# A change to a kernel

A Trainium2 kernel in raw Bass. Each change is traced through the code before it is run; then its result is given, and at the end why.

## The inputs

From the reference program:

~~~python
kernel_name = 'mk_decoder_postln_d1_seqx_r8_2ad802'
~~~

The reference program's inputs, by name, type and shape:

~~~text
x: float32 [32, 128, 128]
ctx_1024: float32 [32, 77, 128]
L0_attn_Wq: float32 [128, 128]
L0_attn_Wk: float32 [128, 128]
L0_attn_Wv: float32 [128, 128]
L0_attn_Wo: float32 [128, 128]
L0_attn_delta: float32 [128]
L0_attn_G1: float32 [128, 64]
L0_attn_G2: float32 [64, 128]
L0_attn_norm_w: float32 [128]
L0_xattn_Wq: float32 [128, 128]
L0_xattn_Wkv: float32 [16, 128]
L0_xattn_Wc: float32 [128, 128]
L0_ffn_router_w: float32 [128, 16]
L0_ffn_router_b: float32 [16]
L0_ffn_w1: float32 [16, 128, 256]
L0_ffn_b1: float32 [16, 256]
L0_ffn_w2: float32 [16, 256, 128]
L0_ffn_b2: float32 [16, 128]
~~~

## The kernel

This version passes the check below. Parts that the changes do not touch are left out, as marked.

~~~python
from contextlib import ExitStack
import concourse.bacc as _bacc
import concourse.mybir as _mybir
import numpy as np
from concourse.bass_utils import run_bass_kernel_spmd as _run
def build(nc, A, out):
    import concourse.bass as bass
    from concourse import mybir
    ALU = mybir.AluOpType
    ACT = mybir.ActivationFunctionType
    AX = mybir.AxisListType
    F32 = mybir.dt.float32
    U32 = mybir.dt.uint32
    F16 = mybir.dt.float16
    P = 128
    E = 128
    B = A["x"].shape[1]
    T = 128
    GB = 4
# ... lines 20 to 22 left out
    DH = E // H
# ... lines 24 to 31 left out
    with ExitStack() as ctx:
        def sb(name, shape, dt=F32):
            return ctx.enter_context(nc.sbuf_tensor(name, shape, dt))
        def sem(name):
            return ctx.enter_context(nc.semaphore(name))
        ps = ctx.enter_context(nc.psum_tensor("bank", [P, 8, 512], F32))
        banks = [ps[:, i, :] for i in range(8)]
        X = sb("X", [P, B, E])
# ... lines 40 to 47 left out
        ident = sb("ident", [P, P])
# ... lines 49 to 51 left out
        C = A["ctxT"].shape[2]
        NH = 16
        DX = E // NH
        QD = 4
        NQ = NH // QD
        KV = DX + 1
        cwq = sb("cwq", [P, E])
# ... lines 59 to 65 stand in the diff
        thr, mult = sb("thr", [P, 1]), sb("mult", [P, 1])
# ... lines 67 to 86 stand in the diff
        aT = sb("aT", [P, E])
        r2 = [sb(f"r2{p}", [P, E]) for p in range(2)]
        st2 = sb("st2", [P, 6])
# ... lines 90 to 96 stand in the diff
        NI = I // P
        N_TOK = B * T
        CAP = N_TOK + P
        LAST = NE * CAP
        NT = N_TOK * TOP // P + NE
# ... lines 102 to 105 left out
        QUAD = 4
# ... lines 107 to 111 left out
        WROW = I + NI * E + NI + E
        xs = nc.dram_tensor("xs", [LAST + P, ROW], F32).ap()
        ys = nc.dram_tensor("ys", [N_TOK * TOP, E], F32).ap()
        rw = sb("rw", [P, NE])
        rb = sb("rb", [P, NE])
        xrow = [sb(f"xrow{p}", [P, TOP, E + 4]) for p in range(4)]
        x2Tb = sb("x2Tb", [P, T])
# ... lines 119 to 131 stand in the diff
        gsum, grec = sb("gsum", [P, B]), sb("grec", [P, B])
        iotaE, baseE = sb("iotaE", [P, NE]), sb("baseE", [P, NE])
        upper16 = sb("upper16", [P, P], F16)
# ... lines 135 to 151 left out
        AT = [passing(f"AT{p}", [P, H, GB, T]) for p in range(2)]
# ... lines 153 to 164 left out
        FB = 2
        NF = B // FB
        YB = UNROLL
# ... lines 168 to 178 left out
        wall = expert_part("wall", [P, NE, WROW])
# ... lines 180 to 187 left out
        def s(name):
            if name not in S:
                S[name] = sem(name)
            return S[name]
        def pause(eng):
            eng.sem_inc(s("waits_over"), 1)
        block = ctx.enter_context(nc.Block())
        first_dma = {"wq": wq, "g1T": g1T, "g2": g2, "wv": wv}
        late_dma = {"wo": wo, "norm_w": norm_w}
        cross_dma = {"cwq": cwq, "cwqT": cwqT, "cwkvT": cwkvT, "cwcT": cwcT, "rw": rw, "rb": rb}
# ... lines 198 to 210 stand in the diff
        def weigh_rows(eng, f):
            y4 = yin[f % YB][:, :, :].rearrange("p c (k e) -> p c k e", k=TOP)
            share = gates[:, FB * f:FB * f + FB, :].unsqueeze(3).to_broadcast([P, FB, TOP, E])
            eng.wait_ge(s(f"rows_in{f % YB}"), 16 * (NT // UNROLL + 1 + f // YB) + 16)
            return eng.tensor_tensor(y4, y4, share, ALU.mult)
        def free(eng, name, n):
            if not (isinstance(n, int) and n < 1):
                eng.wait_ge(s(name), n)
# ... lines 219 to 228 left out
        def _(sp):
# ... lines 230 to 234 left out
            sp.dma_start(xTg[1][:, :], A["xT"][:, GC:2 * GC]).then_inc(s("xT_in1"), 16)
            for name, t in late_dma.items():
                sp.dma_start(t[:, :], A[name]).then_inc(s("late_in"), 16)
            sp.dma_start(X[:, :, :], A["x"]).then_inc(s("x_in"), 16)
            for name, t in cross_dma.items():
                sp.dma_start(t[:, :], A[name]).then_inc(s("cross_w_in"), 16)
# ... lines 241 to 274 stand in the diff
            sp.wait_ge(s("pads0"), 16 * (NE // 2 + 1))
            sp.wait_ge(s("pads1"), 16 * (NE // 2))
            for p in range(4):
                sp.wait_ge(s(f"scattered{p}"), 16 * TOP * (B // 4))
# ... lines 279 to 314 left out
        def _(pool):
            n = 0
            def done(ins):
                nonlocal n
                n += 1
                ins.then_inc(s("pool_setup"), 1)
                pool.wait_ge(s("pool_setup"), n)
            def keep(v, pattern, base, channel, fill=0.0, op=ALU.is_ge):
                done(pool.affine_select(out=v, in_=v, compare_op=op, fill=fill, base=base, pattern=pattern, channel_multiplier=channel))
# ... lines 324 to 346 left out
            def level_decay(g):
                free(pool, "decay_exp", 2 * g)
                for l, h in enumerate(HALVES):
# ... lines 350 to 352 left out
                    ins = pool.tensor_tensor(dlev[:, l, :].rearrange("p (n m) -> p n m", m=m), mids, anchor, ALU.subtract)
# ... lines 354 to 380 left out
            first_part_step(0)
            pool.wait_ge(s("decays"), 2 * 2)
# ... lines 383 to 394 stand in the diff
                keep(rows, [[DX, QD]], DX - 1, -1)
            done(pool.iota(iotaC[:, :], pattern=[[1, C]], base=0, channel_multiplier=0, allow_small_or_imprecise_dtypes=True))
            first_part_step(1)
            pool.wait_ge(s("decays"), 2 * 3)
            done(pool.memset(upper16[:, :], 1.0))
# ... lines 400 to 402 left out
            done(pool.iota(steps128[:, :], pattern=[[P, JT]], base=0, channel_multiplier=0, allow_small_or_imprecise_dtypes=True))
            done(pool.iota(tile_no[:, :], pattern=[[1, NL_]], base=0, channel_multiplier=0, allow_small_or_imprecise_dtypes=True))
            done(pool.memset(ones_e[:, :], 1.0))
            done(pool.memset(pad[:, 0:E], 0.0))
            done(pool.iota(pad[:, E:RW].bitcast(U32), pattern=[[1, 1]], base=NOWHERE, channel_multiplier=0))
# ... lines 408 to 439 stand in the diff
                pause(pool)
                for r in range(TOP):
                    pool.indirect_dma_start(words, bass.IndirectOffsetOnAxis(ap=slots[p][:, r:r + 1], axis=0),
                                            xrow[p][:, r, 0:RW], None).then_inc(s(f"scattered{p}"), 16)
# ... lines 444 to 451 stand in the diff
            scatter(0, B - 1)
            with pool.Fori(0, NT // UNROLL) as i:
# ... lines 454 to 462 left out
        def _(pe):
            psU, psQ, psG, psV = banks[0], banks[1], banks[2], banks[0]
            psN, psL = banks[3:5], {2: banks[5], 3: banks[6]}
            psO, psM, psY, psW = banks[7], banks[7], banks[7], banks[7]
            HP = [slice(h * DH, (h + 1) * DH) for h in range(H)]
# ... lines 468 to 475 left out
            def values1(g):
                pe.wait_ge(s("exps"), 2 * g + 1)
                for b in range(GB):
                    mm = pe.matmul(psV[:, b * E:(b + 1) * E], xTg[g % 2][:, b * T:(b + 1) * T], wv[:, :], start=True, stop=True)
                mm.then_inc(s("v_ps"), 1)
            def near_levels(g):
# ... lines 482 to 487 left out
                for n in range(2):
                    rows = slice(64 * n, 64 * n + 32)
                    for b in range(GB):
                        for h in range(H):
                            mm = pe.matmul(psN[h][rows, 256 + b * 32:256 + (b + 1) * 32], Lk[1][HP[h], b * T + 64 * n:b * T + 64 * n + 32],
# ... lines 493 to 511 left out
            def attended(g):
# ... lines 513 to 516 left out
                for b in range(GB):
                    for h in range(H):
                        mm = pe.matmul(psO[HP[h], b * T:(b + 1) * T], v[g % 2][:, b * E + h * DH:b * E + (h + 1) * DH], AT[g % 2][:, h, b, :], start=True, stop=True)
# ... lines 520 to 523 left out
            def project_out(g):
                pe.wait_ge(s("on_ready"), g + 1)
                for b in range(GB):
                    mm = pe.matmul(psY[:, b * E:(b + 1) * E], on[:, b * T:(b + 1) * T], won[:, :], start=True, stop=True)
# ... lines 528 to 537 left out
            for g in range(NG + 1):
# ... lines 539 to 551 left out
                    values1(g + 1)
                if g < NG:
# ... lines 554 to 597 stand in the diff
                pe.wait_ge(s("E_ready"), NQ * b + NQ)
                free(pe, "outT_ready", b)
                for j in range(2 * half, 2 * half + 2):
                    mm = pe.matmul(psV[32 * j:32 * j + 32, :], w9[p][:, :], Ex[p % 2][:, j, :], start=True, stop=True)
                if half:
                    mm.then_inc(s("V_ps"), 1)
# ... lines 604 to 611 stand in the diff
                pe.wait_ge(s("onehot_ready"), b + 1)
                pe.matmul(psD[:, c_n:c_n + C], ones16[:, :], onehot[p % 2][:, :], start=True, stop=True)
# ... lines 614 to 625 stand in the diff
                b, p = 4 * i + c, c % 4
                pe.wait_ge(s("at_ready"), b + 1)
                free(pe, "aT_ready", b)
                pe.transpose(psT[:, 0:E], at[p % 2][:, :], ident[:, :]).then_inc(s("aT_ps"), 1)
            def route_turn(i, c):
# ... lines 631 to 635 left out
                pe.transpose(psT[:, E:E + T], xrow[p][:, 0, 0:E], ident[:, :]).then_inc(s("x2T_ps"), 1)
            def step(i, c):
# ... lines 638 to 646 stand in the diff
                    values(i, c - 2, 1)
                if there(i, c):
                    greatest(i, c, 0)
                if there(i, c - 3):
                    turn(i, c - 3)
                if there(i, c - 1):
# ... lines 653 to 665 stand in the diff
                    logits(i, c - 1, 2)
                if there(i, c + 1):
# ... lines 668 to 683 left out
                if there(i, c - 4):
                    pe.wait_ge(s("x2T_ready"), t - 3)
                    last = pe.matmul(psD[:, c_lg:c_lg + NE], x2Tb[:, :], rw[:, :], start=True, stop=True)
                if last:
# ... lines 688 to 693 stand in the diff
            pe.matmul(psC[:, 0:NE], ones16[:, :], before[:, :], start=True, stop=True).then_inc(s("count_ps"), 1)
            psX, psH, psY3 = banks[0:2], banks[2:5], banks[5:8]
            pe.wait_ge(s("E_ready"), NQ * B)
# ... lines 697 to 702 left out
            def hidden(i, p):
# ... lines 704 to 707 left out
                for c in range(NI):
                    mm = pe.matmul(psH[p % 3][:, c * P:(c + 1) * P], wcur[p % QUAD][:, c * P:(c + 1) * P], xinT[p % 4][:, :], start=True, stop=True)
                mm.then_inc(s("hid_ps"), 1)
            def outputs(i, p):
                pe.wait_ge(s("hid_ready"), NI * (i + 1))
                pe.wait_ge(s("y_ready"), i + 1)
                for c in range(NI):
                    mm = pe.matmul(psY3[p % 3][:, 0:E], hid[p % 3][:, c, :], wcur[p % QUAD][:, I + c * E:I + (c + 1) * E], start=(c == 0), stop=(c == NI - 1))
# ... lines 716 to 725 left out
            def expert_sum(f):
# ... lines 727 to 731 left out
                for j in range(TOP):
                    mm = pe.matmul(banks[f % 4][:, 0:FB * E].rearrange("p (c e) -> p c e", c=FB), ident[:, :], yin[f % YB][:, :, j * E:(j + 1) * E],
# ... lines 734 to 741 left out
        def _(act):
# ... lines 743 to 796 left out
            def normal(g):
                act.wait_ge(s("norm_steps"), 4 * g + 4)
                for b in range(GB):
                    ins = act.activation(X[:, g * GB + b, :], r1[:, b * E:(b + 1) * E], ACT.Identity, scale=rs1[:, b:b + 1], bias=nm1[:, b:b + 1])
# ... lines 801 to 812 left out
            for g in range(NG + 1):
# ... lines 814 to 830 left out
                if g + 1 < NG:
# ... lines 832 to 838 stand in the diff
                free(act, "rs2_ready", b)
# ... lines 840 to 842 left out
            def front(i, c):
                b, p = 4 * i + c, c % 4
# ... lines 845 to 861 stand in the diff
                free(act, "V_ps", b - 1)
                act.activation(Ex[p % 2][:, j, :], psL2[j % 2][0:C, :], ACT.Exp).then_inc(s("E_ready"), 1)
# ... lines 864 to 868 left out
            def turned(i, c):
# ... lines 870 to 872 left out
                act.activation(aT[:, :], psT[:, 0:E], ACT.Copy).then_inc(s("aT_ready"), 1)
            def route(i, c):
# ... lines 875 to 877 left out
                act.activation(x2Tb[:, :], psT[:, E:E + T], ACT.Copy).then_inc(s("x2T_ready"), 1)
# ... lines 879 to 886 stand in the diff
                    values(i, c - 2)
                if there(i, c - 3):
# ... lines 889 to 898 stand in the diff
                    route(i, c - 4)
                if there(i, c - 1):
                    weights(i, c - 1, 3)
            steps(act, step)
# ... lines 903 to 948 left out
        def _(dve):
            psQ, psL, psO, psY = banks[1], {2: banks[5], 3: banks[6]}, banks[7], banks[7]
            HP = [slice(h * DH, (h + 1) * DH) for h in range(H)]
# ... lines 952 to 998 left out
            def level_take(g, l):
# ... lines 1000 to 1006 left out
                src = psL[l][:, :].rearrange("p (m n r) -> p m n r", n=nb, r=h)
# ... lines 1008 to 1010 left out
            def leaf_take(g):
# ... lines 1012 to 1014 left out
                src = ps[:, 3:5, :].rearrange("p d (b t) -> p (d b) t", t=T)
# ... lines 1016 to 1029 left out
            def moments(g):
                dve.wait_ge(s("norm_steps"), 4 * g + 1)
                for b in range(GB):
                    ins = dve.bn_stats(st1[:, b, :], r1[:, b * E:(b + 1) * E])
                ins.then_inc(s("norm_steps"), 1)
            def combined(g):
                dve.wait_ge(s("norm_steps"), 4 * g + 2)
                pause(dve)
                for b in range(GB):
                    ins = dve.bn_aggr(mv1[:, b, :], st1[:, b, :])
                ins.then_inc(s("norm_steps"), 1)
            def shift(g):
                dve.wait_ge(s("log_steps"), 4 * g + 4)
# ... lines 1043 to 1052 stand in the diff
            scan(0)
            query(0)
            dve.wait_ge(s("late_in"), 16 * len(late_dma))
            dve.tensor_scalar(won[:, :], wo[:, :], norm_w[:, 0:1], None, ALU.mult).then_inc(s("won_ready"), 1)
            dve.wait_ge(s("dve_setup"), dve_setup["zeros"])
            dve.wait_ge(s("pool_setup"), setup_steps["masks"])
            for g in range(NG + 1):
# ... lines 1060 to 1090 left out
                    shift(g - 1)
                if g + 1 < NG:
# ... lines 1093 to 1099 stand in the diff
            def normal(i, c):
                b, p, q = 4 * i + c, c % 4, i + c // 4
                dve.wait_ge(s("rs2_ready"), b + 1)
                if not (isinstance(q, int) and q < 1):
                    dve.wait_ge(s(f"x2_saved{p}"), 16 * q)
                    dve.wait_ge(s(f"scattered{p}"), 16 * TOP * q)
                dve.tensor_scalar(xrow[p][:, :, 0:E], r2[p % 2][:, :].unsqueeze(1).to_broadcast([P, TOP, E]), mv2[p % 2][:, 0:1], rs2[p % 2][:, 0:1],
                                  ALU.subtract, ALU.mult).then_inc(s("x2_ready"), 1)
                dve.tensor_copy(xrow[p][:, :, E:RW].bitcast(U32), results[:, bass.ds(b, 1), :].rearrange("p b k -> p k b")).then_inc(s("row_to"), 1)
# ... lines 1109 to 1155 stand in the diff
                    free(dve, "x2_ready", tail_n - 1)
                    xb = X[:, :, :].rearrange("p b e -> p (b e)")[:, bass.ds(tail_n * E, E)]
                    dve.tensor_tensor(r2[tail_p % 2][:, :], psD[:, c_y2:c_y2 + E], xb, ALU.add).then_inc(s("tail_steps"), 1)
                if value:
                    dve.wait_ge(s("rden_ready"), value_n + 1)
                    free(dve, "aT_ps", value_n - 1)
                    dve.tensor_tensor(at[value_p % 2][:, :].rearrange("p (j h d) -> p h j d", h=QD, d=DX), av[:, :, :, 0:DX],
                                      rden[:, :].rearrange("p (h j) -> p h j", h=QD).unsqueeze(3).to_broadcast([P, QD, NQ, DX]),
                                      ALU.mult).then_inc(s("at_ready"), 1)
                if following:
                    maxima(i, c + 1, 0)
                if place:
                    dve.wait_ge(s("before_ready"), place_n + 1)
# ... lines 1169 to 1177 stand in the diff
                if route:
                    dve.wait_ge(s("lgs_ready"), route_n + 1)
# ... lines 1180 to 1190 stand in the diff
                    dve.bn_aggr(mv2[tail_p % 2][:, :], st2[:, :]).then_inc(s("mv2_ready"), 1)
# ... lines 1192 to 1212 stand in the diff
                    maxima(i, c + 1, 2)
                if there(i, c - 3):
# ... lines 1215 to 1222 stand in the diff
            def then(ins):
                nonlocal chain
                chain += 1
                ins.then_inc(s("table_steps"), 1)
# ... lines 1227 to 1247 left out
            dve.wait_ge(s("top_saved"), B)
            dve.tensor_tensor(gates[:, :, :], topl[:, :, :], topl[:, :, 0:1].to_broadcast([P, B, TOP]), ALU.subtract).then_inc(s("gates0"), 1)
            dve.wait_ge(s("gates1"), 1)
            then(dve.tensor_reduce(gsum[:, :], gates[:, :, :], AX.X, ALU.add))
            then(dve.reciprocal(grec[:, :], gsum[:, :]))
# ... lines 1253 to 1259 stand in the diff
            def results_out(i, written, p):
                dve.wait_ge(s("result_ps"), i + 1)
# ... lines 1262 to 1287 left out
            def stats(f):
                dve.wait_ge(s("r3_ready"), f + 1)
                for c in range(FB):
                    ins = dve.bn_stats(st3[f % 2][:, c, :], r3[f % 4][:, c, :])
                ins.then_inc(s("st3_ready"), 1)
            def spread(f):
                dve.wait_ge(s("st3_ready"), f + 1)
                pause(dve)
                for c in range(FB):
                    ins = dve.bn_aggr(mv3[f % 4][:, c, :], st3[f % 2][:, c, :])
# ... lines 1298 to 1316 left out
    B, T, E = x.shape
# ... lines 1318 to 1332 left out
    B, T, E = np.asarray(inputs["x"]).shape
    nc = _bacc.Bacc("TRN2", target_bir_lowering=False, num_devices=1)
    A = {name: nc.dram_tensor(name + "_dram", a.shape, _mybir.dt.from_np(a.dtype), kind="ExternalInput").ap() for name, a in laid.items()}
# ... lines 1336 to 1340 left out
~~~

## The check

Each version is built for the chip and then run in the instruction-level simulator with its race detector on. The run must end, and the outputs must be finite and agree with the reference within bounds. A version can fail by a data race, a semaphore race, a deadlock, NaN or inf, wrong values, a read of memory that it has not written, or a refusal by the build. The simulator fills memory that was never written with NaN and refuses most reads of bytes that still belong to an earlier tile. The race detector takes semaphore waits and drains, with what follows from them, as order. Queue order serves between TensorE's matmuls and transposes, except in the row-tile case below; on another engine it does not order a compute instruction's write after an earlier compute instruction's read, whatever the distance. It also counts as data races, when nothing orders them, two engines on one PSUM bank and 32-partition quadrant, reads included; two matmuls from different row tiles of one tiling mode into one bank and quadrant; and two Pool instructions in which different Q7 cores both read or both write the same 16 partitions, the cores being counted from each operand's start partition. A wait on an engine's compute instruction covers its earlier compute instructions. Most reads of SBUF or PSUM bytes last written under another tensor's name are refused, padding included.

## Change 1, to the kernel above

~~~diff
--- before.py
+++ after.py
@@ -59,7 +59,6 @@
         cwqT = sb("cwqT", [P, E])
         cwkvT = sb("cwkvT", [P, 2 * DX])
         cwcT = sb("cwcT", [P, E])
-        wqs = sb("wqs", [P, NQ, 3, QD * DX])
         wks = sb("wks", [P, P // DX, DX])
         ident16, ones16 = sb("ident16", [P, P], F16), sb("ones16", [P, P], F16)
         iotaC = sb("iotaC", [P, C])
@@ -67,20 +66,21 @@
         bmask = sb("bmask", [P, QD], F16)
         x1s = [sb(f"x1s{p}", [P, E]) for p in range(4)]
         ctxs = [sb(f"ctxs{p}", [P, C]) for p in range(4)]
-        FW = E + 2 * C
+        FW = E + C
+        c_k, c_v = FW, FW + C
         Fs = [sb(f"Fs{p}", [P, FW]) for p in range(4)]
         mv9 = [sb(f"mv9{p}", [C, KV]) for p in range(4)]
         qs = [sb(f"qs{p}", [P, NQ, T], F16) for p in range(4)]
         top8 = sb("top8", [P, 8])
         idx8 = sb("idx8", [P, 8], U32)
-        idxf = sb("idxf", [P, 1])
+        qhl = [sb(f"qhl{p}", [P, 2, T], F16) for p in range(2)]
+        qtrip = nc.dram_tensor("qtrip", [4, 2, P, T], F16).ap()
         onehot = [sb(f"onehot{p}", [P, C], F16) for p in range(2)]
-        src = [sb(f"src{p}", [P, C], F16) for p in range(2)]
+        src = [sb(f"src{p}", [P, C], F16) for p in range(4)]
         bd = [sb(f"bd{p}", [P, QD, C], F16) for p in range(4)]
         w9 = [sb(f"w9{p}", [C, 32]) for p in range(4)]
-        picks = sb("picks", [P, NQ, KV])
         outT = sb("outT", [P, QD * T])
-        mx16 = [sb(f"mx16{p}", [P, NH], F16) for p in range(2)]
+        mx16 = [sb(f"mx16{p}", [P, NQ, 1 + QD], F16) for p in range(2)]
         Ex = [sb(f"Ex{p}", [C, NQ, QD * T]) for p in range(2)]
         rden = sb("rden", [P, NH])
         at = [sb(f"at{p}", [P, E]) for p in range(2)]
@@ -90,7 +90,8 @@
         mv2 = [sb(f"mv2{p}", [P, 2]) for p in range(2)]
         ln2 = sb("ln2", [P, 1])
         rs2 = [sb(f"rs2{p}", [P, 1]) for p in range(2)]
-        c_av, c_y2, c_s, c_n, c_n1, c_lg, c_rk = 0, 144, 272, 352, 430, 432, 448
+        MASK, TOPS = 96, 96 + 1 + QD
+        c_y2, c_s, c_n, c_n1, c_lg, c_rk = 0, 128, 208, 288, 290, 306
         NE = A["rw"].shape[1]
         TOP = 4
         I = A["w1"].shape[2]
@@ -119,13 +120,11 @@
         lgs = sb("lgs", [P, NE])
         rtop = sb("rtop", [P, 8])
         ridx = sb("ridx", [P, 8], U32)
-        topi = sb("topi", [P, TOP])
         onehots = sb("onehots", [P, TOP, NE])
         slotsel = sb("slotsel", [P, TOP, NE])
         chosen = sb("chosen", [P, NE], F16)
         before = sb("before", [P, NE], F16)
         slot_e = sb("slot_e", [P, NE])
-        slotf = sb("slotf", [P, TOP])
         slots = [sb(f"slots{p}", [P, TOP], U32) for p in range(4)]
         results = sb("results", [P, B, TOP], U32)
         topl, gates = (sb(n, [P, B, TOP]) for n in ("topl", "gates"))
@@ -198,13 +197,13 @@
         MASKED = -30000.0
         SCALE = float(1.0 / np.sqrt(np.float32(DX)))
         FIRST, FULL, REST = -3, 9, B - 3
-        def steps(eng, step):
+        def steps(eng, step, rest=REST):
             for c in range(FIRST, FULL):
                 step(0, c)
-            with eng.Fori(0, (REST - FULL) // 4) as i:
+            with eng.Fori(0, (rest - FULL) // 4) as i:
                 for d in range(4):
                     step(i, FULL + d)
-            for c in range(REST, B + 5):
+            for c in range(rest, B + 5):
                 step(0, c)
         def there(i, c):
             return not isinstance(i, int) or 0 <= c < B
@@ -241,34 +240,53 @@
             for g in range(2, NG):
                 sp.wait_ge(s("v_ps"), g - 1)
                 sp.dma_start(xTg[g % 2][:, :], A["xT"][:, g * GC:(g + 1) * GC]).then_inc(s(f"xT_in{g % 2}"), 16)
+            Xf = X[:, :, :].rearrange("p b e -> p (b e)")
             def fetch(b, p):
-                sp.dma_start(x1s[p][:, :], X[:, :, :].rearrange("p b e -> p (b e)")[:, bass.ds(b * E, E)]).then_inc(s(f"cross_in{p}"), 16)
+                sp.dma_start(x1s[p][:, :], Xf[:, bass.ds(b * E, E)]).then_inc(s(f"cross_in{p}"), 16)
                 sp.dma_start(ctxs[p][:, :], A["ctxT"].rearrange("b p c -> p b c")[:, bass.ds(b, 1), :]).then_inc(s(f"cross_in{p}"), 16)
-            def refetch(b, p):
+            def refetch(i, c):
+                b, p = 4 * i + c, c % 4
                 sp.wait_ge(s("F_ps"), b + 1)
                 pause(sp)
                 fetch(b + 4, p)
-            def save(b, p):
+            def save(i, c):
+                b, p = 4 * i + c, c % 4
                 sp.wait_ge(s("x2_ready"), b + 1)
                 pause(sp)
-                sp.dma_start(X[:, :, :].rearrange("p b e -> p (b e)")[:, bass.ds(b * E, E)], xrow[p][:, 0, 0:E]).then_inc(s(f"x2_saved{p}"), 16)
+                sp.dma_start(Xf[:, bass.ds(b * E, E)], xrow[p][:, 0, 0:E]).then_inc(s(f"x2_saved{p}"), 16)
+            def query_trip(i, c):
+                b, p = 4 * i + c, c % 4
+                sp.wait_ge(s("qlo_ready"), b + 1)
+                free(sp, "L2_ps", NQ * (b - 3))
+                pause(sp)
+                sp.dma_start(qtrip[p].rearrange("k p t -> p k t"), qhl[p % 2][:, :, :]).then_inc(s("q_out"), 16)
+                sp.wait_ge(s("q_out"), 16 * b + 16)
+                pause(sp)
+                for r, kind in enumerate((0, 0, 1)):
+                    sp.dma_start(qs[p][32 * r:32 * r + 32, :, :], qtrip[p, kind].rearrange("(j q) t -> q j t", j=NQ)).then_inc(s(f"q_in{p}"), 16)
+            w1v, w2v = A["w1"].rearrange("e p i -> p e i"), A["w2"].rearrange("e (c p) d -> c p e d", p=P)
+            wall_parts = [(slice(0, I), w1v)] + [(slice(I + n * E, I + (n + 1) * E), w2v[n]) for n in range(NI)]
+            def expert_weights(n):
+                cols, view = wall_parts[n // 4]
+                e = slice(n % 4 * NE // 4, (n % 4 + 1) * NE // 4)
+                sp.dma_start(wall[:, e, cols], view[:, e, :]).then_inc(s("wall_in"), 16)
+            WALL_DMAS = 4 * (1 + NI)
             sp.wait_ge(s("x1_ready"), 1)
             for b in range(GB):
                 fetch(b, b)
             sp.wait_ge(s("x1_ready"), NG)
-            sp.dma_start(wall[:, :, 0:I], A["w1"].rearrange("e p i -> p e i")).then_inc(s("wall_in"), 16)
-            for c in range(NI):
-                sp.dma_start(wall[:, :, I + c * E:I + (c + 1) * E], A["w2"].rearrange("e (c p) d -> c p e d", p=P)[c]).then_inc(s("wall_in"), 16)
             sp.dma_start(wall[:, :, 2 * I:2 * I + NI], A["b1T"]).then_inc(s("wall_in"), 16)
             sp.dma_start(wall[:, :, 2 * I + NI:WROW], A["b2rep"]).then_inc(s("wall_in"), 16)
-            for b in range(8):
-                refetch(b, b % 4)
-            with sp.Fori(0, B // 4 - 3) as i:
-                for p in range(4):
-                    refetch(4 * i + 8 + p, p)
-                    save(4 * i + p, p)
-            for b in range(B - 12, B):
-                save(b, b % 4)
+            def step(i, c):
+                if there(i, c + 1):
+                    query_trip(i, c + 1)
+                if there(i, c + 3) and there(i, c + 7):
+                    refetch(i, c + 3)
+                if there(i, c - 4):
+                    save(i, c - 4)
+                if isinstance(i, int) and 0 <= c - FIRST < WALL_DMAS:
+                    expert_weights(c - FIRST)
+            steps(sp, step, REST - 4)
             sp.wait_ge(s("table_steps"), PAD_STEPS)
             pad_rows(sp, 0)
             sp.dma_start(xs[LAST:LAST + P, 0:RW], pad[:, :]).then_inc(s("pads0"), 16)
@@ -383,12 +401,13 @@
             done(pool.memset(ones16[:, :], 1.0))
             done(pool.memset(ident16[:, :], 0.0))
             keep(ident16[:, :], [[-1, P]], 0, 1, fill=1.0, op=ALU.not_equal)
-            done(pool.memset(thr[:, :], 0.5))
-            done(pool.memset(thr[96:96 + QD, :], 1e9))
-            done(pool.memset(mult[:, :], MASKED / (P - 96 - QD)))
-            done(pool.memset(mult[96:96 + QD, :], -1.0))
+            done(pool.memset(thr[:, :], 1e9))
+            done(pool.memset(thr[MASK:MASK + 1, :], 0.5))
+            done(pool.memset(mult[:, :], -1.0))
+            done(pool.memset(mult[MASK:MASK + 1, :], MASKED))
             done(pool.memset(bmask[:, :], 1.0))
-            keep(bmask[96:96 + QD, :], [[-1, QD]], 0, 1, op=ALU.is_equal)
+            keep(bmask[MASK:P, :], [[-1, QD]], -1, 1, op=ALU.is_equal)
+            done(pool.memset(bmask[MASK:MASK + 1, :], 1.0))
             for blk in range(3):
                 rows = bmask[32 * blk:32 * blk + 32, :]
                 keep(rows, [[-DX, QD]], 0, 1)
@@ -408,32 +427,23 @@
             done(pool.iota(iotaE[:, :], pattern=[[1, NE]], base=0, channel_multiplier=0, allow_small_or_imprecise_dtypes=True))
             first_part_step(2)
             pool.wait_ge(s("decays"), 2 * 4)
+            for p in range(2):
+                done(pool.memset(mx16[p][:, :, 0:1], 1.0))
             for p in range(4):
-                done(pool.memset(qs[p][96:128, :, :], 1.0))
+                done(pool.memset(src[p][MASK:P, :], 0.0))
                 done(pool.memset(mv9[p][:, DX:KV], 1.0))
                 done(pool.memset(w9[p][:, :], 0.0))
-            done(pool.memset(picks[:, :, :], 0.0))
-            keep(picks[:, :, :], [[-32, NQ], [-1, KV]], 0, 1, fill=1.0, op=ALU.not_equal)
             setup_steps["cross"] = n
             for g in range(3, NG):
                 first_part_step(g)
             words = xs.rearrange("n w -> (n w)").unsqueeze(1)
-            def key_halves(i, c):
-                b, p = 4 * i + c, c % 4
-                mk = Fs[p][:, E + C:E + 2 * C]
-                pool.wait_ge(s("F_ready"), b + 1)
-                free(pool, "bd_ready", b - 1)
-                pause(pool)
-                pool.tensor_copy(src[p % 2][0:96, :], mk[0:96, :]).then_inc(s("src_steps"), 1)
-                pool.wait_ge(s("src_steps"), 2 * b + 1)
-                pool.tensor_tensor(src[p % 2][0:32, :], mk[0:32, :], src[p % 2][0:32, :], ALU.subtract).then_inc(s("src_steps"), 1)
             def keys(i, c):
                 b, p = 4 * i + c, c % 4
-                pool.wait_ge(s("src_steps"), 2 * b + 2)
+                pool.wait_ge(s("klo_ready"), b + 1)
                 pool.wait_ge(s("aux_ready"), b + 1)
                 free(pool, "L2_ps", NQ * (b - 3))
-                pool.tensor_tensor(bd[p][:, :, :], src[p % 2][:, :].unsqueeze(1).to_broadcast([P, QD, C]),
-                                   bmask[:, :].unsqueeze(2).to_broadcast([P, QD, C]), ALU.mult).then_inc(s("bd_ready"), 1)
+                pool.tensor_tensor(bd[p][0:TOPS, :, :], src[p][0:TOPS, :].unsqueeze(1).to_broadcast([TOPS, QD, C]),
+                                   bmask[0:TOPS, :].unsqueeze(2).to_broadcast([TOPS, QD, C]), ALU.mult).then_inc(s("bd_ready"), 1)
             def scatter(i, c):
                 b, p = 4 * i + c, c % 4
                 pool.wait_ge(s("slots_ready"), b + 1)
@@ -444,8 +454,6 @@
             def step(i, c):
                 if there(i, c + 1):
                     keys(i, c + 1)
-                if there(i, c + 2):
-                    key_halves(i, c + 2)
                 if there(i, c - 6):
                     scatter(i, c - 6)
             steps(pool, step)
@@ -554,44 +562,43 @@
                     near_levels(g)
                 if g >= 1:
                     project_out(g - 1)
-            psF, psQx, psD, psL1, psV, psL2, psT = banks[0], banks[1], banks[2], banks[3], banks[4], banks[5:7], banks[7]
+            psF, psQx, psB, psD, psL1, psV, psL2, psT = banks[0], banks[0][:, 384:512], banks[1], banks[2], banks[3], banks[4], banks[5:7], banks[7]
             pe.wait_ge(s("pool_setup"), setup_steps["cross"])
-            pe.wait_ge(s("wqs_ready"), 2)
+            pe.wait_ge(s("wks_ready"), 1)
             pe.wait_ge(s("x1_ready"), NG)
             def front(i, c):
                 b, p = 4 * i + c, c % 4
                 pe.wait_ge(s(f"cross_in{p}"), 32 * (i + c // 4) + 32)
-                free(pe, "F_ready", b)
+                free(pe, "klo_ready", b)
+                free(pe, "qlo_ready", b - 1)
                 pe.transpose(psF[:, 0:E], x1s[p][:, :], ident[:, :])
                 pe.matmul(psF[:, E:E + C], cwq[:, :], ctxs[p][:, :], start=True, stop=True)
-                pe.matmul(psF[:, E + C:E + 2 * C], wks[:, :, :].rearrange("p r d -> p (r d)"), ctxs[p][:, :], start=True, stop=True)
-                pe.matmul(psF[0:C, FW:FW + DX], ctxs[p][:, :], cwkvT[:, DX:2 * DX], start=True, stop=True).then_inc(s("F_ps"), 1)
+                pe.matmul(psF[:, c_k:c_k + C], wks[:, :, :].rearrange("p r d -> p (r d)"), ctxs[p][:, :], start=True, stop=True)
+                pe.matmul(psF[0:C, c_v:c_v + DX], ctxs[p][:, :], cwkvT[:, DX:2 * DX], start=True, stop=True).then_inc(s("F_ps"), 1)
             def queries(i, c):
                 b, p = 4 * i + c, c % 4
-                pe.wait_ge(s("F_ready"), b + 1)
-                free(pe, "qlo_ready", b)
-                for j in range(NQ):
-                    mm = pe.matmul(psQx[0:96, j * T:(j + 1) * T], wqs[:, j, :, :].rearrange("p r d -> p (r d)"), Fs[p][:, 0:E], start=True, stop=True)
-                mm.then_inc(s("Qx_ps"), 1)
+                if there(i, c + 1):
+                    pe.wait_ge(s("klo_ready"), b + 2)
+                pe.matmul(psQx, cwqT[:, :], Fs[p][:, 0:E], start=True, stop=True).then_inc(s("Qx_ps"), 1)
             def greatest(i, c, j):
                 b, p = 4 * i + c, c % 4
                 pe.wait_ge(s("bd_ready"), b + 1)
-                pe.wait_ge(s("qlo_ready"), b + 1)
+                pe.wait_ge(s(f"q_in{p}"), 48 * (i + c // 4) + 48)
                 free(pe, "mx_ready", NQ * b + j)
-                pe.matmul(psL1[:, 0:QD * C], qs[p][:, j, :], bd[p][:, :, :].rearrange("p h c -> p (h c)"), start=True, stop=True).then_inc(s("L1_ps"), 1)
+                pe.matmul(psL1[:, 0:QD * C], qs[p][0:MASK + 1, j, :], bd[p][0:MASK + 1, :, :].rearrange("p h c -> p (h c)"), start=True, stop=True).then_inc(s("L1_ps"), 1)
             def maxrows(i, c):
                 b, p = 4 * i + c, c % 4
                 pe.wait_ge(s("mx_ready"), NQ * b + NQ)
                 free(pe, "E_ready", NQ * b - 1)
                 for j in range(NQ):
-                    mm = pe.matmul(psL2[0][96:96 + QD, j * T:(j + 1) * T], mx16[p % 2][:, QD * j:QD * j + QD], ident16[:, :], start=True, stop=True)
+                    mm = pe.matmul(psL2[0][MASK:TOPS, j * T:(j + 1) * T], mx16[p % 2][:, j, :], ident16[:, :], start=True, stop=True)
                 mm.then_inc(s("M_ps"), 1)
             def logits(i, c, j):
                 b, p = 4 * i + c, c % 4
                 pe.wait_ge(s("qmax_ready"), b + 1)
                 free(pe, "E_ready", NQ * b + j - 1)
                 for h in range(QD):
-                    mm = pe.matmul(psL2[j % 2][0:C, h * T:(h + 1) * T], bd[p][:, h, :], qs[p][:, j, :], start=True, stop=True)
+                    mm = pe.matmul(psL2[j % 2][0:C, h * T:(h + 1) * T], bd[p][0:TOPS, h, :], qs[p][0:TOPS, j, :], start=True, stop=True)
                 mm.then_inc(s("L2_ps"), 1)
             def values(i, c, half):
                 b, p = 4 * i + c, c % 4
@@ -604,8 +611,9 @@
             def back(i, c):
                 b = 4 * i + c
                 pe.wait_ge(s("outT_ready"), b + 1)
+                free(pe, "at_ready", b)
                 for h in range(QD):
-                    mm = pe.matmul(psD[:, c_av + h * NQ * KV:c_av + (h + 1) * NQ * KV], outT[:, h * T:(h + 1) * T], picks[:, :, :].rearrange("p j v -> p (j v)"), start=True, stop=True)
+                    mm = pe.transpose(psB[:, h * P:(h + 1) * P], outT[:, h * T:(h + 1) * T], ident[:, :])
                 return mm
             def selection(i, c):
                 b, p = 4 * i + c, c % 4
@@ -614,12 +622,10 @@
                 return pe.matmul(psD[0:C, c_n1:c_n1 + 1], onehot[p % 2][:, :], ones16[:, 0:1], start=True, stop=True)
             def bank_left(i, c):
                 t = 4 * i + c
-                if there(i, c - 2):
-                    pe.wait_ge(s("at_ready"), t - 1)
-                elif there(i, c - 3):
+                if there(i, c - 3):
                     pe.wait_ge(s("tail_steps"), 2 * (t - 3) + 1)
                 elif there(i, c + 2):
-                    pe.wait_ge(s("select_steps"), 3 * (t + 2) + 2)
+                    pe.wait_ge(s("select_steps"), 2 * (t + 2) + 2)
                 elif there(i, c - 5):
                     pe.wait_ge(s("slot_e_ready"), t - 4)
             def turn(i, c):
@@ -638,9 +644,6 @@
                 t = 4 * i + c
                 if there(i, c - 1):
                     maxrows(i, c - 1)
-                if there(i, c + 3):
-                    front(i, c + 3)
-                if there(i, c - 1):
                     logits(i, c - 1, 0)
                 if there(i, c - 2):
                     values(i, c - 2, 0)
@@ -653,13 +656,14 @@
                     logits(i, c - 1, 1)
                 if there(i, c):
                     greatest(i, c, 1)
+                if there(i, c + 3):
+                    front(i, c + 3)
                 last = None
                 bank_left(i, c - 1)
                 if there(i, c + 2):
                     pe.wait_ge(s("F_ready"), t + 3)
                     p = (c + 2) % 4
                     last = pe.matmul(psD[:, c_s:c_s + C], Fs[p][:, 0:E], Fs[p][:, E:E + C], start=True, stop=True)
-                    queries(i, c + 2)
                 if there(i, c):
                     greatest(i, c, 2)
                 if there(i, c - 1):
@@ -688,6 +692,8 @@
                     last.then_inc(s("bank_ps"), 1)
                 else:
                     pe.sem_inc(s("bank_ps"), 1)
+                if there(i, c + 2):
+                    queries(i, c + 2)
             steps(pe, step)
             psC = banks[0]
             pe.wait_ge(s("before_ready"), B + 1)
@@ -832,7 +838,7 @@
                     level_exp(g + 1)
                 if g >= 1:
                     normal(g - 1)
-            psF, psQx, psV, psL2, psT = banks[0], banks[1], banks[4], banks[5:7], banks[7]
+            psF, psQx, psV, psL2, psT = banks[0], banks[0][:, 384:512], banks[4], banks[5:7], banks[7]
             def scales(i, c):
                 b, p = 4 * i + c, c % 4
                 act.wait_ge(s("mv2_ready"), b + 1)
@@ -845,17 +851,20 @@
                 act.wait_ge(s("F_ps"), b + 1)
                 free(act, "bd_ready", b - 3)
                 free(act, "bank_ps", b - 4)
-                act.activation(mv9[p][:, 0:DX], psF[0:C, FW:FW + DX], ACT.Copy)
+                act.activation(mv9[p][:, 0:DX], psF[0:C, c_v:c_v + DX], ACT.Copy)
+                act.activation(src[p][0:MASK, :], psF[0:MASK, c_k:c_k + C], ACT.Copy)
                 act.activation(Fs[p][:, :], psF[:, 0:FW], ACT.Copy).then_inc(s("F_ready"), 1)
             def queries(i, c):
                 b, p = 4 * i + c, c % 4
                 act.wait_ge(s("Qx_ps"), b + 1)
+                if not (isinstance(i, int) and b < 2):
+                    act.wait_ge(s(f"q_in{(c - 2) % 4}"), 48 * (i + (c - 2) // 4) + 48)
+                act.activation(qhl[p % 2][:, 0, :], psQx, ACT.Copy).then_inc(s("qhi_ready"), 1)
+            def maxrows(i, c):
+                b, p = 4 * i + c, c % 4
+                act.wait_ge(s("M_ps"), b + 1)
                 free(act, "L2_ps", NQ * (b - 3))
-                act.activation(qs[p][0:96, :, :].rearrange("p j t -> p (j t)"), psQx[0:96, :], ACT.Copy).then_inc(s("qhi_ready"), 1)
-            def maxrows(i, c):
-                b, p = 4 * i + c, c % 4
-                act.wait_ge(s("M_ps"), b + 1)
-                act.activation(qs[p][96:96 + QD, :, :].rearrange("p j t -> p (j t)"), psL2[0][96:96 + QD, :], ACT.Copy).then_inc(s("qmax_ready"), 1)
+                act.activation(qs[p][MASK:TOPS, :, :].rearrange("p j t -> p (j t)"), psL2[0][MASK:TOPS, :], ACT.Copy).then_inc(s("qmax_ready"), 1)
             def weights(i, c, j):
                 b, p = 4 * i + c, c % 4
                 act.wait_ge(s("L2_ps"), NQ * b + j + 1)
@@ -879,8 +888,8 @@
             def step(i, c):
                 if there(i, c - 1):
                     maxrows(i, c - 1)
-                if there(i, c + 3):
-                    front(i, c + 3)
+                if there(i, c + 1):
+                    queries(i, c + 1)
                 if there(i, c - 1):
                     weights(i, c - 1, 0)
                 if there(i, c - 2):
@@ -889,10 +898,10 @@
                     turned(i, c - 3)
                 if there(i, c - 1):
                     weights(i, c - 1, 1)
+                if there(i, c + 3):
+                    front(i, c + 3)
                 if there(i, c - 4):
                     scales(i, c - 4)
-                if there(i, c + 2):
-                    queries(i, c + 2)
                 if there(i, c - 1):
                     weights(i, c - 1, 2)
                 if there(i, c - 4):
@@ -1043,10 +1052,7 @@
                 dve.scalar_tensor_tensor(nm1[:, :], mv1[:, :, 0], -1.0, rs1[:, :], ALU.mult, ALU.mult).then_inc(s("norm_steps"), 1)
             def cross_weights():
                 dve.wait_ge(s("cross_w_in"), 16 * len(cross_dma))
-                for r in range(3):
-                    ins = dve.tensor_copy(wqs[:, :, r, :], cwqT[:, :].rearrange("p (j d) -> p j d", j=NQ))
-                ins.then_inc(s("wqs_ready"), 1)
-                dve.tensor_scalar(wks[:, :, :], cwkvT[:, 0:DX].unsqueeze(1).to_broadcast([P, P // DX, DX]), SCALE, None, ALU.mult).then_inc(s("wqs_ready"), 1)
+                dve.tensor_scalar(wks[:, :, :], cwkvT[:, 0:DX].unsqueeze(1).to_broadcast([P, P // DX, DX]), SCALE, None, ALU.mult).then_inc(s("wks_ready"), 1)
             cap_forget(0)
             cap_query(0)
             dve.wait_ge(s("dve_setup"), 2)
@@ -1093,7 +1099,7 @@
                     query(g + 1)
                 if g == 0:
                     cross_weights()
-            psQx, psD, psL1 = banks[1], banks[2], banks[3]
+            psF, psQx, psB, psD, psL1 = banks[0], banks[0][:, 384:512], banks[1], banks[2], banks[3]
             dve.wait_ge(s("pool_setup"), setup_steps["cross"])
             dve.tensor_scalar(baseE[:, :], capE[:, :], float(ROW), None, ALU.mult).then_inc(s("baseE_ready"), 1)
             dve.wait_ge(s("baseE_ready"), 1)
@@ -1109,47 +1115,52 @@
             def queries(i, c):
                 b, p = 4 * i + c, c % 4
                 dve.wait_ge(s("qhi_ready"), b + 1)
-                dve.memset(qs[p][96:96 + QD, :, :], 0.0)
-                lo = qs[p][64:96, :, :].rearrange("p j t -> p (j t)")
-                dve.tensor_tensor(lo, psQx[64:96, :], lo, ALU.subtract).then_inc(s("qlo_ready"), 1)
+                dve.tensor_tensor(qhl[p % 2][:, 1, :], psQx, qhl[p % 2][:, 0, :], ALU.subtract).then_inc(s("qlo_ready"), 1)
+            def key_rest(i, c):
+                b, p = 4 * i + c, c % 4
+                dve.wait_ge(s("F_ready"), b + 1)
+                dve.tensor_tensor(src[p][0:32, :], psF[0:32, c_k:c_k + C], src[p][0:32, :], ALU.subtract).then_inc(s("klo_ready"), 1)
             def maxima(i, c, j):
                 b, p = 4 * i + c, c % 4
                 dve.wait_ge(s("L1_ps"), NQ * b + j + 1)
                 if j == 0:
                     free(dve, "M_ps", b - 1)
-                dve.tensor_reduce(mx16[p % 2][:, QD * j:QD * j + QD], psL1[:, 0:QD * C].rearrange("p (h c) -> p h c", c=C), AX.X, ALU.max).then_inc(s("mx_ready"), 1)
+                dve.tensor_reduce(mx16[p % 2][:, j, 1:1 + QD], psL1[:, 0:QD * C].rearrange("p (h c) -> p h c", c=C), AX.X, ALU.max).then_inc(s("mx_ready"), 1)
             def step(i, c):
                 t = 4 * i + c
                 following = there(i, c + 1)
+                if there(i, c + 1):
+                    queries(i, c + 1)
                 dve.wait_ge(s("bank_ps"), t - FIRST + 1)
                 pause(dve)
+                if there(i, c + 3):
+                    key_rest(i, c + 3)
                 select, select_n, select_p = there(i, c + 2), t + 2, (c + 2) % 4
                 count, count_n, count_p = there(i, c + 1), t + 1, (c + 1) % 4
                 value, value_n, value_p = there(i, c - 2), t - 2, (c - 2) % 4
                 tail, tail_n, tail_p = there(i, c - 3), t - 3, (c - 3) % 4
                 route, route_n = there(i, c - 4), t - 4
                 place, place_n, place_p = there(i, c - 5), t - 5, (c - 5) % 4
-                av = psD[:, c_av:c_av + NH * KV].rearrange("p (h j v) -> p h j v", h=QD, v=KV)
+                av = psB[:, :].rearrange("p (h j v) -> p h j v", h=QD, j=NQ)
                 scores = psD[:, c_s:c_s + C]
                 if count:
-                    free(dve, "bd_ready", count_n - 1)
-                    dve.tensor_scalar(src[count_p % 2][96:128, :], psD[96:128, c_n:c_n + C], thr[96:128, 0:1], mult[96:128, 0:1], ALU.is_le, ALU.mult)
+                    dve.tensor_scalar(src[count_p][MASK:TOPS, :], psD[MASK:TOPS, c_n:c_n + C], thr[MASK:TOPS, 0:1], mult[MASK:TOPS, 0:1], ALU.is_le, ALU.mult)
                     dve.tensor_scalar(w9[count_p][:, 0:KV], mv9[count_p][:, :], psD[0:C, c_n1:c_n1 + 1], None, ALU.mult).then_inc(s("aux_ready"), 1)
                 if select:
-                    free(dve, "select_steps", 3 * select_n)
+                    free(dve, "select_steps", 2 * select_n)
                     pause(dve)
                     dve.max(top8[:, :], scores).then_inc(s("select_steps"), 1)
                 if value:
                     free(dve, "at_ready", value_n)
                     dve.reciprocal(rden[:, :].rearrange("p (h j) -> p h j", h=QD), av[:, :, :, DX]).then_inc(s("rden_ready"), 1)
                 if route:
-                    free(dve, "route_steps", 4 * route_n)
+                    free(dve, "route_steps", 3 * route_n)
                     dve.tensor_tensor(lgs[:, :], psD[:, c_lg:c_lg + NE], rb[:, :], ALU.add).then_inc(s("lgs_ready"), 1)
                 if place:
-                    free(dve, "place_steps", 2 * place_n)
+                    free(dve, "place_steps", place_n)
                     dve.scalar_tensor_tensor(slot_e[:, :], psD[:, c_rk:c_rk + NE], float(ROW), baseE[:, :], ALU.mult, ALU.add).then_inc(s("slot_e_ready"), 1)
                 if select:
-                    dve.wait_ge(s("select_steps"), 3 * select_n + 1)
+                    dve.wait_ge(s("select_steps"), 2 * select_n + 1)
                     pause(dve)
                     dve.max_index(idx8[:, :], top8[:, :], scores).then_inc(s("select_steps"), 1)
                 if tail:
@@ -1169,9 +1180,6 @@
                     dve.tensor_tensor(before[:, :], before[:, :], chosen[:, :], ALU.add).then_inc(s("before_ready"), 1)
                     dve.wait_ge(s("slot_e_ready"), place_n + 1)
                     dve.tensor_tensor(slotsel[:, :, :], onehots[:, :, :], slot_e[:, :].unsqueeze(1).to_broadcast([P, TOP, NE]), ALU.mult).then_inc(s("place_steps"), 1)
-                if select:
-                    dve.wait_ge(s("select_steps"), 3 * select_n + 2)
-                    dve.tensor_copy(idxf[:, :], idx8[:, 0:1]).then_inc(s("select_steps"), 1)
                 if tail:
                     dve.wait_ge(s("tail_steps"), 2 * tail_n + 1)
                     dve.bn_stats(st2[:, :], r2[tail_p % 2][:, :]).then_inc(s("tail_steps"), 1)
@@ -1180,11 +1188,13 @@
                     pause(dve)
                     dve.max(rtop[:, :], lgs[:, :]).then_inc(s("route_steps"), 1)
                 if place:
-                    dve.wait_ge(s("place_steps"), 2 * place_n + 1)
-                    dve.tensor_reduce(slotf[:, :], slotsel[:, :, :], AX.X, ALU.add).then_inc(s("place_steps"), 1)
+                    dve.wait_ge(s("place_steps"), place_n + 1)
+                    dve.wait_ge(s("row_to"), place_n + 1)
+                    with nc.allow_low_precision(reason="whole numbers below 2 to the 24"):
+                        dve.tensor_reduce(slots[place_p][:, :], slotsel[:, :, :], AX.X, ALU.add).then_inc(s("slots_ready"), 1)
                 if select:
-                    dve.wait_ge(s("select_steps"), 3 * select_n + 3)
-                    dve.tensor_scalar(onehot[select_p % 2][:, :], iotaC[:, :], idxf[:, 0:1], None, ALU.is_equal).then_inc(s("onehot_ready"), 1)
+                    dve.wait_ge(s("select_steps"), 2 * select_n + 2)
+                    dve.tensor_scalar(onehot[select_p % 2][:, :], iotaC[:, :], idx8[:, 0:1], None, ALU.is_equal).then_inc(s("onehot_ready"), 1)
                 if tail:
                     dve.wait_ge(s("tail_steps"), 2 * tail_n + 2)
                     pause(dve)
@@ -1192,21 +1202,15 @@
                 if following:
                     maxima(i, c + 1, 1)
                 if route:
-                    dve.wait_ge(s("route_steps"), 4 * route_n + 1)
+                    dve.wait_ge(s("route_steps"), 3 * route_n + 1)
                     pause(dve)
                     dve.max_index(ridx[:, :], rtop[:, :], lgs[:, :]).then_inc(s("route_steps"), 1)
                     dve.tensor_copy(topl[:, bass.ds(route_n, 1), :], rtop[:, 0:TOP].unsqueeze(1)).then_inc(s("top_saved"), 1)
-                if place:
-                    dve.wait_ge(s("place_steps"), 2 * place_n + 2)
-                    dve.wait_ge(s("row_to"), place_n + 1)
-                    dve.tensor_copy(slots[place_p][:, :], slotf[:, :]).then_inc(s("slots_ready"), 1)
                 if route:
-                    dve.wait_ge(s("route_steps"), 4 * route_n + 2)
-                    dve.tensor_copy(topi[:, :], ridx[:, 0:TOP]).then_inc(s("route_steps"), 1)
-                    dve.wait_ge(s("route_steps"), 4 * route_n + 3)
-                    dve.tensor_tensor(onehots[:, :, :], iotaE[:, :].unsqueeze(1).to_broadcast([P, TOP, NE]), topi[:, :].unsqueeze(2).to_broadcast([P, TOP, NE]),
+                    dve.wait_ge(s("route_steps"), 3 * route_n + 2)
+                    dve.tensor_tensor(onehots[:, :, :], iotaE[:, :].unsqueeze(1).to_broadcast([P, TOP, NE]), ridx[:, 0:TOP].unsqueeze(2).to_broadcast([P, TOP, NE]),
                                       ALU.is_equal).then_inc(s("route_steps"), 1)
-                    dve.wait_ge(s("route_steps"), 4 * route_n + 4)
+                    dve.wait_ge(s("route_steps"), 3 * route_n + 3)
                     with nc.allow_low_precision(reason="a sum of one at most"):
                         dve.tensor_reduce(chosen[:, :], onehots[:, :, :].rearrange("p k e -> p e k"), AX.X, ALU.add).then_inc(s("chosen_ready"), 1)
                 if following:
@@ -1215,8 +1219,6 @@
                     normal(i, c - 3)
                 if following:
                     maxima(i, c + 1, 3)
-                if there(i, c + 3):
-                    queries(i, c + 3)
             steps(dve, step)
             psC = banks[0]
             chain = 0
@@ -1253,7 +1255,7 @@
             then(dve.tensor_tensor(gates[:, :, :], gates[:, :, :], grec[:, :].unsqueeze(2).to_broadcast([P, B, TOP]), ALU.mult))
             psY3 = banks[5:8]
             wrow = wall[:, :, :].rearrange("p e w -> p (e w)")
-            dve.wait_ge(s("wall_in"), 16 * (NI + 3))
+            dve.wait_ge(s("wall_in"), 16 * (4 * (1 + NI) + 2))
             dve.sem_inc(s("y_ready"), 3)
             def expert_weights(i, p, col):
                 dve.tensor_copy(wcur[p % QUAD][:, :], wrow[:, bass.ds(dve.snap(col, min_val=0, max_val=(NE - 1) * WROW), WROW)]).then_inc(s("w_ready"), 1)
~~~

### Trace

1. Diff, in order.
- Buffers: `wqs`, `idxf`, `picks`, `topi`, `slotf` go; `qhl`, DRAM `qtrip` come; `src` grows to four; `FW` drops to E+C; `mx16` becomes [P, NQ, 5]; the psD columns are renumbered.
- `steps` gains `rest`.
- SP: `query_trip` (`q_out`, `q_in{p}`), `refetch`, `save`, `expert_weights` in one `step`.
- Pool: new thr/mult/bmask values and memsets; `key_halves` goes; `keys` is cut to TOPS rows.
- PE: psF and psQx share bank 0, psB takes bank 1; `front` moves after `greatest(i, c, 1)`; `queries` moves to the end of the step.
- ACT: `queries(i, c + 1)` early, `front(i, c + 3)` later, `src` written here.
- DVE: `queries(i, c + 1)` opens the step, `key_rest` is new, the select/route/place chains are shorter, and the wall count changes.

2. Space and columns. `c_s` 128 to `c_n` 208 gives C at most 80. Then `c_k` is at most 208 and `c_v` at most 288, so `c_v + 8` is at most 296, below 384 where psQx begins. psD ends near `c_rk` 306 plus NE. One matmul output stays in a bank. SBUF: `wqs` alone frees 4·3·32·4 = 1536 bytes per partition; `qhl` adds 2·2·128·2 = 1024, two `src` at most 320; `Fs` frees 4·C·4. Closed.

3. Operands. Is `idx8[:, 0:1]` (U32) legal as a pointer scalar for `is_equal`? The Trainium skill, in its page on DVE scalar operands, has the engine convert a 1/2/4-byte pointer scalar to fp32 on load, exact below 2^24. `slots` as a U32 reduce output is under `allow_low_precision`. Starts are at 0, 32, 64 and 96. No refusal is visible, though any stricter builder check on scalar dtype cannot be seen.

4. First writers. qs rows 0 to 95 come from three DMAs of 32 rows; row 96 and the four after it from ACT `maxrows`. But `greatest` reads `qs[p][0:MASK + 1, j, :]`, row 96 included, before `maxrows` of the same b. Who wrote row 96? The third `enumerate((0, 0, 1))` block covers rows 64 to 95. The setup loop still begins `for p in range(4):`, and the removed line is `done(pool.memset(qs[p][96:128, :, :], 1.0))`. So on the first use of each slot, row 96 has no printed writer, unless `maxrows` comes first.

5. Does `maxrows(0)` precede `greatest(0, 0)`? No: PE `maxrows` waits `mx_ready` NQ, which needs all four `greatest(0, j)`. `qs` is made once by `sb("qs{p}")`; no printed line writes row 96 earlier. Thus `greatest(0, 0)` would read an unwritten row, provided it issues. The order against any hang has to be settled.

6. PE at step c = 0, first part: `greatest(0, 0)` waits `bd_ready` ≥ 1 and `q_in0` ≥ 48. Are these reachable? Steps -3 and -2:
- PE step -3: `front(0)` has no positive waits, `bank_ps` = 1, no queries (c + 2 = -1).
- DVE step -3: `key_rest(0)`, `klo_ready` = 1.
- PE step -2: `front(1)` needs `klo_ready` ≥ 1; then `bank_ps` = 2; `queries(0)` waits `klo_ready` ≥ 2.
- DVE step -2: `key_rest(1)` gives 2, so `Qx_ps` = 1.

7. Step -1: ACT `queries(0)` then DVE `queries(0)` give `qlo_ready` = 1. PE `front(2)` waits `klo_ready` ≥ 2 and `qlo_ready` ≥ 1, both met. `bank_ps` = 3, DVE does `key_rest(2)` and the count for b = 0, and `aux_ready` = 1. Pool `keys(0)` gives `bd_ready` = 1. SP `query_trip(0)` sees `qlo_ready` ≥ 1, stores, waits `q_out` ≥ 16, then loads three times: `q_in0` = 48. So `greatest(0, 0)` does issue.

8. It reads `qs[0][0:97, 0, :]` as stationary, against `bd[0][0:97]`. Row 96 of qs is NaN or flagged as unwritten. The row's role is the mask: `mx16[p][:, :, 0:1]` is set to 1.0 so that `maxrows` writes 1.0 into row 96, but only afterwards. Could a printed or left-out line supply 1.0? The Pool hunk from `for p in range(2): done(pool.memset(mx16...` to `setup_steps["cross"] = n` is whole and has none for qs. Lines left out at 400 to 402 and 324 to 346 precede and were there alongside the removed memset. The finding stands.

9. Also on the same step, PE `front(3)`, placed after `greatest(0, 1)`, waits `free(pe, "qlo_ready", b - 1)`, i.e. ≥ 2, meaning DVE `queries(1)`. That opens DVE step 0, after DVE step -1, which contains `maxima(i, c + 1, 2)` for b = 0 and waits `L1_ps` ≥ 3. The third increment is `greatest(0, 2)`, issued on PE after `front(3)`. PE waits DVE and DVE waits PE: a cycle no schedule avoids.

10. Which is met first? `greatest(0, 0)` executes before PE reaches `front(3)`, and `greatest(0, 1)` before it too. The read of row 96 is then earlier in the run than the hang, and the simulator fills unwritten memory with NaN. A stop at the read, or NaN arriving through `psL1` into `mx16`, would precede the stall.

11. Remaining places. `q_in{p}` has one slot's three DMAs in flight and waits the full 48. `qhl` reuse waits `q_in` of b - 2, which follows `q_out`. `wall_in` totals 4(1 + NI) + 2 = printed count. On the last trip, PE `queries(B - 1)` at step B - 3 has no `front`, so its usual `qlo_ready` wait for psQx readers is absent; a possible race, but far behind.

12. Weighing. Two certain faults lie in PE step 0: the read of qs row 96 with no printed writer at `greatest(0, 0)`, and the cycle at `front(3)` over `qlo_ready` ≥ 2 and `L1_ps` ≥ 3. The read is met first in the run, and the hang only after it. Forecast: failure by a read of unwritten memory, with the deadlock as the alternative should that row be filled on a line left out.

Verdict before the run: it reads memory that it has not written, or goes out of bounds (chance of passing: 2 in 100).

### Result

The version read memory that it had not written, or went out of bounds.

~~~text
RuntimeError: Attempt to read data for sbuf tensor qs0 (id: 51) accessed memory that's partially uninitialized
~~~

## Trying a fix

Steps 5 and 8 found the fault: `qs0` in the message is `qs[0]`, read by `greatest(0, 0)` over rows 0 to 96 with row 96 unwritten. All four slots need 1.0 there. Step 9's cycle is repaired too, by moving both `front` calls; step 11's missing `qlo_ready` wait is added.

~~~diff
--- before.py
+++ after.py
@@ -432,4 +432,5 @@
             for p in range(4):
                 done(pool.memset(src[p][MASK:P, :], 0.0))
+                done(pool.memset(qs[p][MASK:MASK + 1, :, :], 1.0))
                 done(pool.memset(mv9[p][:, DX:KV], 1.0))
                 done(pool.memset(w9[p][:, :], 0.0))
@@ -580,4 +581,5 @@
                 if there(i, c + 1):
                     pe.wait_ge(s("klo_ready"), b + 2)
+                free(pe, "qlo_ready", b)
                 pe.matmul(psQx, cwqT[:, :], Fs[p][:, 0:E], start=True, stop=True).then_inc(s("Qx_ps"), 1)
             def greatest(i, c, j):
@@ -657,6 +659,4 @@
                 if there(i, c):
                     greatest(i, c, 1)
-                if there(i, c + 3):
-                    front(i, c + 3)
                 last = None
                 bank_left(i, c - 1)
@@ -693,4 +693,6 @@
                 else:
                     pe.sem_inc(s("bank_ps"), 1)
+                if there(i, c + 3):
+                    front(i, c + 3)
                 if there(i, c + 2):
                     queries(i, c + 2)
@@ -899,6 +901,4 @@
                 if there(i, c - 1):
                     weights(i, c - 1, 1)
-                if there(i, c + 3):
-                    front(i, c + 3)
                 if there(i, c - 4):
                     scales(i, c - 4)
@@ -909,4 +909,6 @@
                 if there(i, c - 1):
                     weights(i, c - 1, 3)
+                if there(i, c + 3):
+                    front(i, c + 3)
             steps(act, step)
             psX, psH = banks[0:2], banks[2:5]
~~~

The memset supplies row 96 until `maxrows` rewrites it with the same 1.0. PE `front` now follows the likely place of `greatest(i, c, 3)`, so DVE can reach `queries(i, c + 1)`. ACT `front` follows `scales` and `route`, whose results DVE and PE need first. The added wait protects the last psQx write. The main risks are an order in the left-out PE lines and a race that the early stop hid. Chance of passing: 72 in 100.

The patched version passed the check.

The run confirms the memset as the cure for the refused read, and shows that the whole patch leaves no deadlock or reported race; the patched version was not run on a chip. The moves of both `front` calls and the added `qlo_ready` wait had no run of their own. The wait repeats PE `front`'s except for `queries(B - 1)`. Given up is `front`'s place ahead of the psD matmuls on PE, and ahead of `scales`, `route` and the later `weights` on ACT. That `greatest(i, c, 3)` comes earlier was a guess at left-out lines.

## Why change 1 failed

The rule is the check's refusal to read unwritten memory. Before the change, Pool's memset of `qs[p][96:128, :, :]` filled row 96 and the mask rows, which were then 100 to 127, ahead of `setup_steps["cross"]`, on which PE waits. DVE `queries` also set rows 96 to 99 to 0 before `greatest` read them. The change deletes both writes and makes row 96 the mask row.

The second fault is a cycle of waits, which no schedule gets past. Before the change psF and psQx had separate banks, and `front` waited only for its inputs and `F_ready`. Once they share bank 0, the check's rule on two engines in one bank and quadrant calls for a `qlo_ready` wait, and that wait must stand where DVE can still meet it. PE `queries` lost its own `free(pe, "qlo_ready", b)` in the change, which leaves `queries(B - 1)` without cover.

On a chip (not run) the row multiplies `bd` row 96, which holds 0 or MASKED, so leftover bytes give arbitrary or NaN maxima in each slot's first use; by the code that is a real defect, though the size of the damage depends on those bytes.

The trace in hindsight. The forecast was right. Steps 4 and 5 decided it, and step 10 put the read ahead of the hang. Step 6 is false at "`front(0)` has no positive waits": it waits `cross_in0` ≥ 32, which the first `fetch` meets, so the conclusion holds. Step 8 leaned on left-out lines for the absence of another writer; the message settles that. The hang of step 9 recounts correctly, but no run shows it. The patched version lacks it: PE `front(3)` now follows `greatest(0, 2)`, and ACT `front` follows `scales` and `route`. The race step 11 suspects at `queries(B - 1)` is closed there by the wait for DVE `queries(B - 2)`.

To carry over. When a change deletes a setup memset and narrows the operand slices, check each row of the first read against the remaining writers, and whether a writer of that row itself waits on the read. When two buffers come to share a bank, check that the new wait does not stand ahead of work that its signaller needs.
